# A change to a kernel

A Trainium2 kernel in Tile for eight cores. Each change is traced through the code before it is run; then its result is given, and at the end why.

## The inputs

From the reference program:

~~~python
kernel_name = 'mk_adj_preln_d2_adj_r2_700eb2'
~~~

The reference program's inputs, by name, type and shape, before any split over the cores:

~~~text
x: bfloat16 [6144, 128]
adj: bfloat16 [6144, 6144]
L0_gnn_u: bfloat16 [6144, 2]
L0_gnn_W1: bfloat16 [128, 128]
L0_gnn_b1: bfloat16 [128]
L0_gnn_W2: bfloat16 [128, 128]
L0_gnn_b2: bfloat16 [128]
L0_gnn_Wg: bfloat16 [256, 128]
L0_gnn_bg: bfloat16 [128]
L0_gnn_Wn: bfloat16 [128, 2]
L0_gnn_bn: bfloat16 [2]
L0_gnn_g_in: bfloat16 [128]
L0_gnn_b_in: bfloat16 [128]
L0_gnn_g_out: bfloat16 [128]
L0_gnn_b_out: bfloat16 [128]
L1_gnn_W: bfloat16 [128, 128]
L1_gnn_b: bfloat16 [128]
L1_gnn_a_s: bfloat16 [128, 1]
L1_gnn_a_r: bfloat16 [128, 1]
~~~

## The kernel

This version passes the check below.

~~~python
import heapq
from concourse import mybir
import concourse.bass as bass
A = mybir.AluOpType
F = mybir.ActivationFunctionType
BF = mybir.dt.bfloat16
F32 = mybir.dt.float32
R8 = ("core_a", "core_b", "hbm")
NT = 6
NJ = 48
HW = 132
NA = 4
def input_shard_spec():
    return {"adj": (R8, None), "x": (R8, None), "L0_gnn_u": (R8, None)}
def row(ap):
    return ap.rearrange("(o d) -> o d", o=1)
def col(ap):
    return ap.rearrange("(d o) -> d o", o=1)
def kernel(tc, ins, outs):
    nc = tc.nc
    V, S, T, G, SP = nc.vector, nc.scalar, nc.tensor, nc.gpsimd, nc.sync
    adj, out = ins["adj"], outs[0]
    groups = [list(range(8))]
    with tc.sbuf_pool(name="const", bufs=1) as cp, tc.sbuf_pool(name="big", bufs=1) as big, \
            tc.sbuf_pool(name="ep", bufs=2) as ep, tc.sbuf_pool(name="l1", bufs=3) as l1:
        def kt(shape, dt, name):
            return cp.tile(shape, dt, name=name)
        AT = big.tile([128, NT, NJ, 128], BF, name="AT")
        NM = big.tile([128, NT, NJ, 128], BF, name="NM")
        zall = big.tile([128, 8 * NT * 128], BF, name="zall")
        zv = zall[:].rearrange("p (r t d) -> p r t d", r=8, t=NT)
        hall = [big.tile([128, 8, NA, HW], BF, name="hallA"), big.tile([128, 8, NT - NA, HW], BF, name="hallB")]
        hmine = kt([128, NT, HW], BF, "hmine")
        zmine = kt([128, NT, 128], BF, "zmine")
        scr = NM[:, 2:4, :, :].rearrange("p a j q -> p (a j q)")
        pos = [0]
        def sc(dims, dt):
            n = 1
            for d in dims:
                n *= d
            w = n * (2 if dt == F32 else 1)
            ap = scr[:, pos[0]:pos[0] + w]
            pos[0] += w
            assert pos[0] <= 2 * NJ * 128
            if dt == F32:
                ap = ap.bitcast(F32)
            if len(dims) == 2:
                ap = ap.rearrange("p (a b) -> p a b", a=dims[0])
            return ap
        xb = sc([NT, 128], BF)
        ub = kt([128, NT, 2], BF, "ub")
        gin = sc([128], BF)
        bin_ = sc([128], BF)
        wnb = sc([128, 2], BF)
        bnr = kt([128, 2], BF, "bnr")
        SP.dma_start(out=xb, in_=ins["x"][:, :].rearrange("(t p) d -> p t d", p=128))
        SP.dma_start(out=ub[:], in_=ins["L0_gnn_u"][:, :].rearrange("(t p) d -> p t d", p=128))
        SP.dma_start(out=wnb, in_=ins["L0_gnn_Wn"][:, :].partition_broadcast(128))
        SP.dma_start(out=gin, in_=ins["L0_gnn_g_in"][:].partition_broadcast(128))
        SP.dma_start(out=bin_, in_=ins["L0_gnn_b_in"][:].partition_broadcast(128))
        SP.dma_start(out=bnr[:], in_=ins["L0_gnn_bn"][:].partition_broadcast(128))
        w1 = sc([128], BF)
        SP.dma_start(out=w1, in_=ins["L0_gnn_W1"][:, :])
        an = [NM[:, 4, :, :], NM[:, 5, :, :]]
        SP.dma_start(out=an[0], in_=adj[0:128, :].rearrange("p (j q) -> p j q", q=128))
        w2 = sc([128], BF)
        wg = sc([2, 128], BF)
        wl = sc([128], BF)
        asr = kt([128, 2], BF, "asr")
        bl1 = kt([128, 1], BF, "bl1")
        brow = kt([1, 4, 128], BF, "brow")
        gout = kt([128, 128], BF, "gout")
        bout = sc([128], BF)
        for k, nm in enumerate(("L0_gnn_b1", "L0_gnn_bg", "L0_gnn_b2", "L1_gnn_b")):
            SP.dma_start(out=brow[:, k, :], in_=row(ins[nm][:]))
        SP.dma_start(out=w2, in_=ins["L0_gnn_W2"][:, :])
        SP.dma_start(out=wg, in_=ins["L0_gnn_Wg"][:, :].rearrange("(k p) d -> p k d", p=128))
        SP.dma_start(out=wl, in_=ins["L1_gnn_W"][:, :])
        SP.dma_start(out=an[1], in_=adj[128:256, :].rearrange("p (j q) -> p j q", q=128))
        SP.dma_start(out=asr[:, 0:1], in_=ins["L1_gnn_a_r"][:, :])
        SP.dma_start(out=asr[:, 1:2], in_=ins["L1_gnn_a_s"][:, :])
        SP.dma_start(out=bl1[:], in_=col(ins["L1_gnn_b"][:]))
        SP.dma_start(out=gout[:], in_=ins["L0_gnn_g_out"][:].partition_broadcast(128))
        SP.dma_start(out=bout, in_=ins["L0_gnn_b_out"][:].partition_broadcast(128))
        ident = kt([128, 128], BF, "ident")
        ones = kt([128, 128], BF, "ones")
        mhalf = kt([128, NT], F32, "mhalf")
        zrow = kt([1, 400], BF, "zrow")
        G.memset(mhalf[:], -0.5)
        G.memset(ident[:], 0.0)
        G.affine_select(out=ident[:], in_=ident[:], compare_op=A.not_equal, fill=1.0, base=0,
                        pattern=[[-1, 128]], channel_multiplier=1)
        G.memset(ones[:], 1.0)
        G.memset(zrow[:], 0.0)
        G.memset(hmine[:, :, 131:132], 0.0)
        pv_ = tc.psum_pool(name="pv", bufs=1)
        pv = pv_.__enter__()
        pe_ = tc.psum_pool(name="pe", bufs=2)
        pe = pe_.__enter__()
        ph_ = tc.psum_pool(name="ph", bufs=1)
        ph = ph_.__enter__()
        pn_ = tc.psum_pool(name="pn", bufs=1)
        pn = pn_.__enter__()
        def rstd(dst, var_ap, n):
            V.tensor_scalar(out=dst, in0=var_ap, scalar1=1e-5, scalar2=None, op0=A.add)
            return G.tensor_tensor(out=dst, in0=dst, in1=mhalf[:, 0:n], op=A.pow)
        def stats(src, n, st, mv, rs):
            for t in range(n):
                V.bn_stats(out=st[:, t, :], in_=src[:, t, :])
            for t in range(n):
                V.bn_aggr(out=mv[:, t, :], in_=st[:, t, :])
            return rstd(rs, mv[:, 0:n, 1], n)
        def warm(n, pw=None):
            pw = pw or pe.tile([128, 384], F32, name="pq")
            for k in range(n):
                T.matmul(pw[:], lhsT=ones[:], rhs=ones[:, None, :].to_broadcast([128, 3, 128]), start=True, stop=True)
            return pw
        pw = warm(32)
        wk = lambda n, shape: kt([128] + shape, F32, n)
        uc = wk("uc", [NT, 2])
        gd = wk("gd", [NT])
        cb = wk("cb", [4])
        st1, mv1, rs1, nm1 = wk("st1", [NT, 6]), wk("mv1", [NT, 2]), wk("rs1", [NT]), wk("nm1", [NT])
        st2, mv2, rs2 = wk("st2", [NT, 6]), wk("mv2", [NT, 2]), wk("rs2", [NT])
        dot, gate = wk("dot", [NT]), wk("gate", [NT])
        gateb = kt([128, NT], BF, "gateb")
        h = sc([NT, 128], F32)
        hb = kt([128, NT, 128], BF, "hb")
        xn = sc([NT, 128], BF)
        wd = sc([128], F32)
        wdg = sc([128], F32)
        junk = sc([128], F32)
        V.tensor_scalar(out=uc[:], in0=ub[:], scalar1=1e-10, scalar2=1.0, op0=A.max, op1=A.min)
        S.activation(out=uc[:], in_=uc[:], func=F.Ln)
        V.tensor_scalar(out=uc[:], in0=uc[:], scalar1=-1.0, scalar2=1e-10, op0=A.mult, op1=A.add)
        S.activation(out=uc[:], in_=uc[:], func=F.Ln)
        hv = [slice(0, 3), slice(3, 6)]
        for s_ in hv:
            stats(xb[:, s_, :], 3, st1[:, s_, :], mv1[:, s_, :], rs1[:, s_])
        V.tensor_tensor(out=wd, in0=wnb[:, :, 1], in1=wnb[:, :, 0], op=A.subtract)
        V.scalar_tensor_tensor(out=wdg, in0=wd, scalar=1.0, in1=gin, op0=A.mult, op1=A.mult, accum_out=cb[:, 0:1])
        V.scalar_tensor_tensor(out=junk, in0=wd, scalar=1.0, in1=bin_, op0=A.mult, op1=A.mult, accum_out=cb[:, 1:2])
        for s_ in hv:
            V.scalar_tensor_tensor(out=nm1[:, s_], in0=mv1[:, s_, 0], scalar=-1.0, in1=rs1[:, s_], op0=A.mult, op1=A.mult)
            for t in range(s_.start, s_.stop):
                S.activation(out=h[:, t, :], in_=xb[:, t, :], func=F.Relu, scale=rs1[:, t:t + 1], bias=nm1[:, t:t + 1])
        V.tensor_tensor(out=gd[:], in0=uc[:, :, 1], in1=uc[:, :, 0], op=A.subtract)
        V.tensor_tensor(out=cb[:, 2:3], in0=bnr[:, 0:1], in1=bnr[:, 1:2], op=A.subtract)
        V.tensor_tensor(out=cb[:, 2:3], in0=cb[:, 2:3], in1=cb[:, 1:2], op=A.subtract)
        V.tensor_scalar(out=gd[:], in0=gd[:], scalar1=cb[:, 2:3], scalar2=None, op0=A.add)
        V.tensor_scalar(out=cb[:, 3:4], in0=cb[:, 0:1], scalar1=-1.0, scalar2=None, op0=A.mult)
        for s_ in hv:
            hold = stats(h[:, s_, :], 3, st2[:, s_, :], mv2[:, s_, :], rs2[:, s_])
            for t in range(s_.start, s_.stop):
                V.scalar_tensor_tensor(out=junk, in0=h[:, t, :], scalar=1.0, in1=wdg, op0=A.mult, op1=A.mult,
                                       accum_out=dot[:, t:t + 1])
            V.scalar_tensor_tensor(out=dot[:, s_], in0=mv2[:, s_, 0], scalar=cb[:, 3:4], in1=dot[:, s_],
                                   op0=A.mult, op1=A.add)
        for s_ in hv:
            V.tensor_tensor(out=dot[:, s_], in0=dot[:, s_], in1=rs2[:, s_], op=A.mult)
            V.tensor_tensor(out=gate[:, s_], in0=dot[:, s_], in1=gd[:, s_], op=A.is_gt)
            for t in range(s_.start, s_.stop):
                V.tensor_scalar(out=xn[:, t, :], in0=h[:, t, :], scalar1=mv2[:, t, 0:1], scalar2=rs2[:, t:t + 1],
                                op0=A.subtract, op1=A.mult)
            V.tensor_tensor(out=xn[:, s_, :], in0=xn[:, s_, :], in1=gin[:, None, :].to_broadcast([128, 3, 128]), op=A.mult)
            V.tensor_tensor(out=xn[:, s_, :], in0=xn[:, s_, :], in1=bin_[:, None, :].to_broadcast([128, 3, 128]), op=A.add)
            for t in range(s_.start, s_.stop):
                V.tensor_scalar(out=zmine[:, t, :], in0=xn[:, t, :], scalar1=gate[:, t:t + 1], scalar2=None, op0=A.mult)
        tc.hold_ready_signals(groups, hold.ins)
        with tc.collective(replica_groups=groups, shared_outs=[zall[:]], sems=1) as cc:
            inc = cc.remote_dma_broadcast_einops(zv, zmine[:], remote_sem=cc.sems[0],
                                                 repeat="R p t d -> S p R t d")
            cc.wait_inc(cc.sems[0], inc, acquire=[zall[:]])
        rhs1 = kt([128, 3, 128], BF, "rhs1")
        rhs2 = kt([128, 3, 128], BF, "rhs2")
        rb = kt([1, 3, 128], BF, "rb")
        wcat = kt([128, 130], BF, "wcat")
        wsb = kt([128, 128], BF, "wsb")
        bcat = kt([1, 130], BF, "bcat")
        sb0 = kt([128, 1], F32, "sb0")
        xnT = kt([128, NT, 128], BF, "xnT")
        gbc = kt([128, NT, 128], BF, "gbc")
        x1 = kt([128, NT, 128], F32, "x1")
        for k, c1, c2 in ((0, 0.5, -0.5), (2, 0.5, 0.5)):
            G.tensor_scalar(out=rhs1[:, k, :], in0=w1, scalar1=c1, scalar2=None, op0=A.mult)
            G.tensor_scalar(out=rhs2[:, k, :], in0=w2, scalar1=c2, scalar2=None, op0=A.mult)
        G.tensor_copy(out=rhs1[:, 1, :], in_=wg[:, 0, :])
        G.tensor_copy(out=rhs2[:, 1, :], in_=wg[:, 1, :])
        G.tensor_tensor(out=x1[:], in0=xb, in1=bout[:, None, :].to_broadcast([128, NT, 128]), op=A.add)
        G.tensor_tensor(out=rb[:, 0, :], in0=brow[:, 0, :], in1=brow[:, 2, :], op=A.subtract)
        G.tensor_scalar(out=rb[:, 0, :], in0=rb[:, 0, :], scalar1=0.5, scalar2=None, op0=A.mult)
        G.tensor_copy(out=rb[:, 1, :], in_=brow[:, 1, :])
        G.tensor_tensor(out=rb[:, 2, :], in0=brow[:, 0, :], in1=brow[:, 2, :], op=A.add)
        G.tensor_scalar(out=rb[:, 2, :], in0=rb[:, 2, :], scalar1=0.5, scalar2=None, op0=A.mult)
        G.memset(wcat[:, 128:129], 0.0)
        G.memset(bcat[:, 128:129], 1.0)
        G.tensor_copy(out=bcat[:, 0:128], in_=brow[:, 3, :])
        S.copy(out=hb[:], in_=h)
        V.tensor_copy(out=gateb[:], in_=gate[:])
        with tc.psum_pool(name="ptr", bufs=2) as ptr:
            def nat(it):
                for b in range(6):
                    pt = ptr.tile([128, 8, 128], BF, name="ptr")
                    for k in range(8):
                        T.transpose(pt[:, k, :], an[it][:, b * 8 + k, :], ident[:])
                    if it == 0 and b < 4 or b % 2:
                        S.copy(out=AT[:, it, b * 8:b * 8 + 8, :], in_=pt[:])
                    else:
                        V.tensor_copy(out=AT[:, it, b * 8:b * 8 + 8, :], in_=pt[:])
            nat(0)
            pt = ptr.tile([128, 8, 128], BF, name="ptr")
            for t in range(NT):
                T.transpose(pt[:, t, :], xn[:, t, :], ident[:])
            T.transpose(pt[:, 6, :], wl, ident[:])
            V.tensor_copy(out=xnT[:], in_=pt[:, 0:NT, :])
            V.tensor_copy(out=wcat[:, 0:128], in_=pt[:, 6, :])
            nat(1)
            for half in range(2):
                pg = pe.tile([128, 384], F32, name="pq")
                for t in range(3):
                    T.matmul(pg[:, t * 128:(t + 1) * 128], lhsT=gateb[:, 3 * half + t:3 * half + t + 1].to_broadcast([128, 128]),
                             rhs=ident[:], start=True, stop=True)
                S.copy(out=gbc[:, 3 * half:3 * half + 3, :], in_=pg[:])
            pa = pe.tile([128, 384], F32, name="pq")
            T.matmul(pa[:, 0:2], lhsT=wl, rhs=asr[:], start=True, stop=True)
            T.matmul(pa[:, 2:3], lhsT=bl1[:].to_broadcast([128, 128]), rhs=asr[:, 1:2], start=True, stop=True)
            T.matmul(pa[0:1, 4:5], lhsT=bl1[:], rhs=asr[:, 0:1], start=True, stop=True)
            S.copy(out=wcat[:, 129:130], in_=pa[:, 0:1])
            S.copy(out=wsb[:], in_=pa[:, 1:2].to_broadcast([128, 128]))
            S.copy(out=sb0[:], in_=pa[:, 2:3])
            S.copy(out=bcat[:, 129:130], in_=pa[0:1, 4:5])
        pacc_ = tc.psum_pool(name="pacc", bufs=1)
        pacc = pacc_.__enter__()
        sbc = kt([128, NT, 128], BF, "sbc")
        s025 = kt([128, NT, 128], BF, "s025")
        stf, mvf, rsf = wk("stf", [NT, 6]), wk("mvf", [NT, 2]), wk("rsf", [NT])
        stg, mvg, rsg = wk("stg", [NT, 6]), wk("mvg", [NT, 2]), wk("rsg", [NT])
        def negmask(it):
            for q in range(6):
                js = slice(8 * q, 8 * q + 8)
                V.tensor_scalar(out=NM[:, it, js, :], in0=AT[:, it, js, :], scalar1=0.0, scalar2=-1.0, op0=A.is_gt, op1=A.add)
                yield 0.55
        vt = pv.tile([128, 4, 128], F32, name="vt")
        pneg = []
        n_det = 3 * NJ
        det = [0]
        def nat5():
            for it in range(2, NT - 1):
                SP.dma_start_transpose(out=AT[:, it, :, :], in_=adj[it * 128:(it + 1) * 128, :])
            SP.dma_start(out=an[1], in_=adj[640:768, :].rearrange("p (j q) -> p j q", q=128))
            yield 22.7
            for b in range(6):
                pt = pn.tile([128, 8, 128], BF, name="pn")
                for k in range(8):
                    T.transpose(pt[:, k, :], an[1][:, b * 8 + k, :], ident[:])
                S.copy(out=AT[:, 5, b * 8:b * 8 + 8, :], in_=pt[:])
                yield 0.9
            pneg.append(pn.tile([128, 8, 128], BF, name="pn")[:, 0:2, :].rearrange("p a b -> p (a b)").bitcast(F32))
        def detect(n):
            for _ in range(n):
                k = det[0]
                det[0] += 1
                T.matmul(pneg[0], lhsT=NM[:, k // NJ, k % NJ, :], rhs=AT[:, k // NJ, k % NJ, :], start=(k == 0),
                         stop=(k == n_det - 1))
        def layer0(t):
            v2 = vt[:, t % 2, :]
            pq = pe.tile([128, 384], F32, name="pq")
            T.matmul(pq[:], lhsT=ones[0:1, :], rhs=rb[:], start=True, stop=False)
            T.matmul(pq[:, 256:384], lhsT=ident[:], rhs=hb[:, t, :], start=False, stop=False)
            T.matmul(pq[:], lhsT=xnT[:, t, :], rhs=rhs1[:], start=False, stop=False)
            for j in range(NJ):
                T.matmul(v2, lhsT=zv[:, j // NT, j % NT, :], rhs=AT[:, t, j, :], start=(j == 0), stop=(j == NJ - 1))
                if j % 8 == 7:
                    yield 0.53
            v2b = ep.tile([128, 128], BF, name="v2b")
            th = ep.tile([128, 128], F32, name="th")
            f = ep.tile([128, 128], F32, name="f")
            y = ep.tile([128, 128], F32, name="y")
            h1 = ep.tile([128, 128], BF, name="h1")
            h1T = ep.tile([128, 128], BF, name="h1T")
            V.tensor_tensor(out=v2b[:], in0=v2, in1=gbc[:, t, :], op=A.mult)
            yield 0.35
            T.matmul(pq[:], lhsT=v2b[:], rhs=rhs2[:], start=False, stop=True)
            yield 0.4
            S.activation(out=th[:], in_=pq[:, 128:256], func=F.Tanh, scale=0.5)
            yield 0.35
            V.tensor_tensor(out=f[:], in0=th[:], in1=pq[:, 0:128], op=A.mult)
            yield 0.33
            V.tensor_tensor(out=f[:], in0=f[:], in1=pq[:, 256:384], op=A.add)
            yield 0.33
            V.bn_stats(out=stf[:, t, :], in_=f[:])
            yield 0.33
            V.bn_aggr(out=mvf[:, t, :], in_=stf[:, t, :])
            yield 0.2
            rstd(rsf[:, t:t + 1], mvf[:, t:t + 1, 1], 1)
            V.scalar_tensor_tensor(out=y[:], in0=f[:], scalar=mvf[:, t, 0:1], in1=gout[:], op0=A.subtract, op1=A.mult)
            yield 0.85
            V.scalar_tensor_tensor(out=x1[:, t, :], in0=y[:], scalar=rsf[:, t:t + 1], in1=x1[:, t, :], op0=A.mult, op1=A.add)
            yield 0.33
            V.bn_stats(out=stg[:, t, :], in_=x1[:, t, :])
            yield 0.33
            V.bn_aggr(out=mvg[:, t, :], in_=stg[:, t, :])
            yield 0.2
            pows.append(rstd(rsg[:, t:t + 1], mvg[:, t:t + 1, 1], 1))
            yield 0.85
            V.tensor_scalar(out=h1[:], in0=x1[:, t, :], scalar1=mvg[:, t, 0:1], scalar2=rsg[:, t:t + 1], op0=A.subtract, op1=A.mult)
            yield 0.4
            p = ph.tile([128, 512], F32, name="ph")
            hT = p[:, 448:512].bitcast(BF)
            T.transpose(hT, h1[:], ident[:])
            yield 0.3
            V.tensor_scalar(out=h1T[:], in0=hT, scalar1=0.0, scalar2=None, op0=A.max)
            yield 0.3
            T.matmul(p[:, 0:130], lhsT=ones[0:1, :], rhs=bcat[:], start=True, stop=False)
            T.matmul(p[:, 0:130], lhsT=h1T[:], rhs=wcat[:], start=False, stop=True)
            T.matmul(p[:, 256:384], lhsT=wsb[:], rhs=h1T[:], start=True, stop=True)
            yield 0.5
            S.copy(out=hmine[:, t, 0:130], in_=p[:, 0:130])
            S.activation(out=sbc[:, t, :], in_=p[:, 256:384], func=F.Identity, bias=sb0[:])
            yield 0.35
            V.tensor_tensor(out=hmine[:, t, 130:131], in0=p[:, 129:130], in1=hmine[:, t, 129:130], op=A.subtract)
            yield 0.25
            V.tensor_scalar(out=s025[:, t, :], in0=sbc[:, t, :], scalar1=0.25, scalar2=None, op0=A.mult)
            done.append(t)
        done = []
        quiet = [0]
        pows = []
        def exchange(dst, src):
            with tc.collective(replica_groups=groups, shared_outs=[dst], sems=1) as cc:
                inc = cc.remote_dma_broadcast_einops(dst, src, remote_sem=cc.sems[0], repeat="R p t d -> S p R t d")
                cc.wait_inc(cc.sems[0], inc, acquire=[dst])
        rneg = [kt([128, 8, NA], F32, "rnegA"), kt([128, 8, NT - NA], F32, "rnegB")]
        rpos = [kt([128, 8, NA], F32, "rposA"), kt([128, 8, NT - NA], F32, "rposB")]
        def rvec(g):
            V.tensor_tensor(out=rpos[g][:], in0=hall[g][:, :, :, 129], in1=hall[g][:, :, :, 130], op=A.add)
            V.tensor_scalar(out=rneg[g][:], in0=rpos[g][:], scalar1=-1.0, scalar2=None, op0=A.mult)
            V.tensor_scalar(out=rpos[g][:], in0=rpos[g][:], scalar1=1.25, scalar2=None, op0=A.mult)
        acc = [pacc.tile([128, 3, 129], F32, name="acc%d" % g) for g in range(2)]
        for g in range(2):
            T.matmul(acc[g][:], lhsT=zrow[:, 0:128], rhs=zrow[:, 0:387], start=True, stop=False, skip_group_check=True)
        class Chunk:
            def __init__(self, n, jts, i0, ni, pc):
                self.jts, self.i0, self.ni, self.w, self.pc, self.nj = jts, i0, ni, ni * 128, pc, len(jts)
                self.m = zall[:, (n % 6) * 1024:(n % 6) * 1024 + 1024]
                self.sl = slice(i0, i0 + ni)
                self.m4 = self.m.rearrange("p (b a q) -> p b a q", a=ni, b=self.nj)
                self.m3 = self.m.rearrange("p (b c) -> p b c", b=self.nj)
            def jcol(self, k):
                g, r, t = self.jts[k]
                return r * NT + NA * g + t
            def scores(self):
                for k, (g, r, t) in enumerate(self.jts):
                    V.tensor_scalar(out=self.m4[:, k], in0=sbc[:, self.sl, :], scalar1=rneg[g][:, r, t:t + 1],
                                    scalar2=rpos[g][:, r, t:t + 1], op0=A.max, op1=A.add)
            def add(self):
                sv = s025[:, self.sl, :].rearrange("p a q -> p (a q)")
                for eng, lo, hi in ((G, 0, self.pc), (V, self.pc, self.w)):
                    eng.tensor_tensor(out=self.m3[:, :, lo:hi], in0=self.m3[:, :, lo:hi],
                                      in1=sv[:, None, lo:hi].to_broadcast([128, self.nj, hi - lo]), op=A.add)
            def mult(self):
                k = 0
                while k < self.nj:
                    e = k + 1
                    while e < self.nj and self.jcol(e) == self.jcol(e - 1) + 1:
                        e += 1
                    j0 = self.jcol(k)
                    V.tensor_tensor(out=self.m4[:, k:e], in0=self.m4[:, k:e],
                                    in1=AT[:, self.sl, j0:j0 + e - k, :].rearrange("p a b q -> p b a q"), op=A.mult)
                    k = e
            def expo(self):
                self.p = l1.tile([128, 1024], BF, name="p", bufs=4)
                S.activation(out=self.p[:], in_=self.m, func=F.Exp, scale=0.8)
            def pe(self, last):
                p4 = self.p[:].rearrange("p (b a q) -> p b a q", a=self.ni, b=self.nj)
                for k, (g, r, t0) in enumerate(self.jts):
                    rhs = hall[g][:, r, t0, 0:129]
                    for a in range(self.ni):
                        t = self.i0 + a
                        T.matmul(acc[t // 3][:, t % 3, :], lhsT=NM[:, t, self.jcol(k), :], rhs=rhs, start=False,
                                 stop=False, skip_group_check=True)
                        T.matmul(acc[t // 3][:, t % 3, :], lhsT=p4[:, k, a, :], rhs=rhs, start=False,
                                 stop=last and k == self.nj - 1, skip_group_check=True)
        om = lambda t: zmine[:, t, :] if t < NA else hmine[:, t, 0:128]
        rd, okd = wk("rd", [NT]), wk("okd", [NT])
        negs = wk("negs", [40])
        bad = wk("bad", [4])
        D_LO, D_HI = 0.04, 1e30
        def finish(ts):
            for t in ts:
                V.reciprocal(out=rd[:, t:t + 1], in_=acc[t // 3][:, t % 3, 128:129])
                V.scalar_tensor_tensor(out=om(t), in0=acc[t // 3][:, t % 3, 0:128], scalar=rd[:, t:t + 1],
                                       in1=x1[:, t, :], op0=A.mult, op1=A.add)
        def check_rows(t0, t1):
            for a, b in ((t0, min(t1, 3)), (max(t0, 3), t1)):
                if a < b:
                    D = acc[a // 3][:, a % 3:a % 3 + b - a, 128]
                    V.tensor_scalar(out=okd[:, a:b], in0=D, scalar1=D_HI, scalar2=None, op0=A.is_le)
                    V.scalar_tensor_tensor(out=okd[:, a:b], in0=D, scalar=D_LO, in1=okd[:, a:b], op0=A.is_ge, op1=A.mult)
        def send(g):
            i0, ni, w, src = ((0, NA, 128, zmine[:, 0:NA, :]), (NA, NT - NA, HW, hmine[:, NA:NT, :]))[g]
            ov = NM[:, g, :, :].rearrange("p a b -> p (a b)")[:, 0:8 * ni * w].rearrange("p (r t d) -> p r t d", r=8, t=ni)
            exchange(ov, src)
            orow = out[:, :].rearrange("(r t p) d -> p r t d", r=8, p=128)
            for t in range(ni):
                SP.dma_start(out=orow[:, :, i0 + t, :], in_=ov[:, :, t, 0:128])
            return ov
        def negscan(k):
            t, j = 3 + k // 12, (k % 12) * 4
            S.activation(out=vt[:], in_=AT[:, t, j:j + 4, :], func=F.Relu, scale=-1.0, accum_out=negs[:, k:k + 1])
        def neg_flag():
            V.scalar_tensor_tensor(out=vt[:, 0, :], in0=pneg[0], scalar=1.0, in1=ident[:], op0=A.mult, op1=A.mult,
                                   accum_out=negs[:, 36:37])
            V.tensor_reduce(out=bad[:, 0:1], in_=negs[:, 0:37], axis=mybir.AxisListType.X, op=A.add)
            V.tensor_scalar(out=bad[:, 0:1], in0=bad[:, 0:1], scalar1=0.0, scalar2=None, op0=A.is_gt)
            V.tensor_scalar(out=bad[:, 0:1], in0=bad[:, 0:1], scalar1=-1.0, scalar2=None, op0=A.mult)
        def row_flag():
            V.tensor_reduce(out=bad[:, 1:2], in_=okd[:], axis=mybir.AxisListType.X, op=A.add)
            V.tensor_scalar(out=hmine[:, NA:NT, 128], in0=bad[:, 1:2].to_broadcast([128, 2]), scalar1=bad[:, 0:1],
                            scalar2=float(NT), op0=A.add, op1=A.not_equal)
        def fallback():
            flat = lambda ap: ap.rearrange("p a j q -> p (a j q)")
            X = flat(NM[:, 2:4]).bitcast(F32).rearrange("p (j q) -> p j q", q=128)
            tmp = flat(NM[:, 4:5]).bitcast(F32)
            U = tmp[:, 0:1024].rearrange("p (j q) -> p j q", q=128)
            M1 = tmp[:, 1024:2048].rearrange("p (j q) -> p j q", q=128)
            rall = tmp[:, 2048:2096]
            mx = tmp[:, 2112:2240]
            mrow = tmp[:, 2240:2241]
            mxb = tmp[:, 2304:2368].bitcast(BF)
            dg = tmp[:, 2368:2432].bitcast(BF)
            pb = NM[:, 5]
            rv = rall.rearrange("p (r t) -> p r t", t=NT)
            for g, sl in ((0, slice(0, NA)), (1, slice(NA, NT))):
                V.tensor_scalar(out=rv[:, :, sl], in0=rneg[g][:], scalar1=-1.0, scalar2=None, op0=A.mult)
            pm, pT = fps[:, 0:128], fps[:, 256:320].bitcast(BF)
            for t in range(NT):
                for q in range(6):
                    js = slice(8 * q, 8 * q + 8)
                    V.tensor_tensor(out=U, in0=sbc[:, t, None, :].to_broadcast([128, 8, 128]),
                                    in1=rall[:, js, None].to_broadcast([128, 8, 128]), op=A.add)
                    V.scalar_tensor_tensor(out=U, in0=U, scalar=0.2, in1=U, op0=A.mult, op1=A.max)
                    V.tensor_tensor(out=U, in0=U, in1=AT[:, t, js, :], op=A.mult)
                    V.tensor_scalar(out=M1, in0=AT[:, t, js, :], scalar1=0.0, scalar2=-1.0, op0=A.is_gt, op1=A.add)
                    V.scalar_tensor_tensor(out=U, in0=M1, scalar=1.0, in1=U, op0=A.add, op1=A.mult)
                    V.scalar_tensor_tensor(out=X[:, js, :], in0=M1, scalar=9e15, in1=U, op0=A.mult, op1=A.add)
                V.tensor_reduce(out=mx, in_=X.rearrange("p j q -> p q j"), axis=mybir.AxisListType.X, op=A.max)
                V.tensor_copy(out=mxb, in_=mx)
                T.transpose(pT, mxb, ident[:])
                V.tensor_reduce(out=mrow, in_=pT, axis=mybir.AxisListType.X, op=A.max)
                V.tensor_scalar(out=dg, in0=ident[:], scalar1=mrow, scalar2=None, op0=A.mult)
                T.matmul(pm, lhsT=ones[:], rhs=dg, start=True, stop=True)
                V.tensor_tensor(out=X, in0=X, in1=pm[:, None, :].to_broadcast([128, NJ, 128]), op=A.subtract)
                S.activation(out=pb, in_=X, func=F.Exp)
                for j in range(NJ):
                    r, tt = j // NT, j % NT
                    rhs = hall[0][:, r, tt, 0:129] if tt < NA else hall[1][:, r, tt - NA, 0:129]
                    T.matmul(acc[t // 3][:, t % 3, :], lhsT=pb[:, j, :], rhs=rhs, start=(j == 0), stop=(j == NJ - 1),
                             skip_group_check=True)
                finish([t])
        specs = [([(0, r, t0), (0, r, t0 + 1)], 0, NA, 352) for r in range(8) for t0 in (0, 2)]
        specs += [([(1, r, 0), (1, r, 1)], 0, NA, 352) for r in range(8)]
        n1 = len(specs)
        specs += [([(0, r, t) for t in range(4)], NA, 2, 216) for r in range(8)]
        specs += [([(1, r + e, t) for e in range(2) for t in range(2)], NA, 2, 216) for r in range(0, 8, 2)]
        n2 = len(specs)
        LAG = 2
        heap = []
        def at(time, gen):
            heapq.heappush(heap, (time, len(heap) + order[0], gen))
            order[0] += 100
        order = [0]
        chunks = []
        def attention():
            for s_ in range(n2 + LAG):
                if s_ < n2:
                    chunks.append(Chunk(s_, *specs[s_]))
                    chunks[s_].scores()
                    yield 0.4
                    chunks[s_].add()
                    yield 0.3
                c_ = s_ - LAG
                if c_ >= 0:
                    chunks[c_].mult()
                    yield 0.3
                    chunks[c_].expo()
                    detect(4 if c_ < 6 else 5 if c_ < 30 else 0)
                    for k in range(6 * (c_ - 6) // 5, 6 * (c_ - 5) // 5):
                        negscan(k) if k >= 0 else None
                    chunks[c_].pe(c_ in (n1 - 1, n2 - 1))
                    yield 0.5
                if c_ == n1 + 1:
                    finish(range(0, NA))
                    check_rows(0, NA)
                if c_ == n1 + 4:
                    send(0)
            neg_flag()
            finish(range(NA, NT))
            check_rows(NA, NT)
            row_flag()
        def slow(gen, skip, factor):
            for k, dt in enumerate(gen):
                yield dt if k < skip else dt * factor
        for t, start, f in ((0, 30.0, 1.0), (1, 33.3, 1.0), (2, 36.7, 1.0), (3, 42.0, 1.0), (4, 47.5, 1.0), (5, 56.0, 1.4)):
            at(start, slow(layer0(t), 6, f))
        for t, start, f in ((0, 31.0, 1.0), (1, 36.5, 1.0), (2, 41.0, 1.0), (3, 46.5, 1.0), (4, 66.0, 4.0), (5, 80.0, 4.0)):
            at(start, slow(negmask(t), 0, f))
        at(30.0, nat5())
        def exch(g):
            while len(done) < (NA, NT)[g]:
                yield 0.1
            exchange(hall[g][:], hmine[:, (0, NA)[g]:(NA, NT)[g], :])
            quiet[0] = (0, 3)[g]
            yield (3.4, 9.0)[g]
            rvec(g)
        at(50.0, exch(0))
        at(56.5, attention())
        at(60.0, exch(1))
        with tc.manual_schedule():
            while heap:
                time, o, gen = heapq.heappop(heap)
                try:
                    dt = next(gen)
                    heapq.heappush(heap, (time + dt, o, gen))
                except StopIteration:
                    pass
            assert det[0] == n_det, det
            ovb = send(1)
            fps = ph.tile([128, 512], F32, name="ph")
            flg = kt([128, 8], BF, "flg")
            flag = kt([1, 1], mybir.dt.int32, "flag")
            V.tensor_copy(out=flg[:], in_=ovb[:, :, 0, 128])
            T.matmul(fps[0:1, 400:408], lhsT=ones[:, 0:1], rhs=flg[:], start=True, stop=True)
            V.tensor_reduce(out=bad[0:1, 2:3], in_=fps[0:1, 400:408], axis=mybir.AxisListType.X, op=A.max)
            V.tensor_scalar(out=flag[:], in0=bad[0:1, 2:3], scalar1=0.0, scalar2=None, op0=A.is_gt)
        redo = nc.values_load(flag[0:1, 0:1], min_val=0, max_val=1)
        with tc.If(redo > 0):
            fallback()
            send(0)
            send(1)
        for c in (pacc_, pn_, ph_, pe_, pv_):
            c.__exit__(None, None, None)
~~~

## The check

Each version is built for the chip and then run in the instruction-level simulator with its race detector on. The run must end, and the outputs must be finite and agree with the reference within bounds. A version can fail by a data race, a semaphore race, a deadlock, NaN or inf, wrong values, a read of memory that it has not written, or a refusal by the build. The simulator fills memory that was never written with NaN and refuses most reads of bytes that still belong to an earlier tile. Tile gives a tile its slot at its first write; tiles of one tag take their slots in the order in which the code first writes them, while other ready work may be reordered; a deadlock over slots is found when the kernel is built.

## Change 1, to the kernel above

~~~diff
--- before.py
+++ after.py
@@ -203,6 +203,8 @@
                     pt = ptr.tile([128, 8, 128], BF, name="ptr")
                     for k in range(8):
                         T.transpose(pt[:, k, :], an[it][:, b * 8 + k, :], ident[:])
+                    if it == 1:
+                        warm(2, pw)
                     if it == 0 and b < 4 or b % 2:
                         S.copy(out=AT[:, it, b * 8:b * 8 + 8, :], in_=pt[:])
                     else:
@@ -237,9 +239,11 @@
         stg, mvg, rsg = wk("stg", [NT, 6]), wk("mvg", [NT, 2]), wk("rsg", [NT])
         def negmask(it):
             for q in range(6):
+                if it > 3 and q:
+                    yield 'none', 0.0, 2.0
                 js = slice(8 * q, 8 * q + 8)
                 V.tensor_scalar(out=NM[:, it, js, :], in0=AT[:, it, js, :], scalar1=0.0, scalar2=-1.0, op0=A.is_gt, op1=A.add)
-                yield 0.55
+                yield 'V', 0.335, 0.0
         vt = pv.tile([128, 4, 128], F32, name="vt")
         pneg = []
         n_det = 3 * NJ
@@ -248,13 +252,14 @@
             for it in range(2, NT - 1):
                 SP.dma_start_transpose(out=AT[:, it, :, :], in_=adj[it * 128:(it + 1) * 128, :])
             SP.dma_start(out=an[1], in_=adj[640:768, :].rearrange("p (j q) -> p j q", q=128))
-            yield 22.7
+            yield 'SP', 0.0, 22.7
             for b in range(6):
                 pt = pn.tile([128, 8, 128], BF, name="pn")
                 for k in range(8):
                     T.transpose(pt[:, k, :], an[1][:, b * 8 + k, :], ident[:])
+                yield 'PE', 0.53, 0.2
                 S.copy(out=AT[:, 5, b * 8:b * 8 + 8, :], in_=pt[:])
-                yield 0.9
+                yield 'S', 0.9, -0.5
             pneg.append(pn.tile([128, 8, 128], BF, name="pn")[:, 0:2, :].rearrange("p a b -> p (a b)").bitcast(F32))
         def detect(n):
             for _ in range(n):
@@ -271,7 +276,7 @@
             for j in range(NJ):
                 T.matmul(v2, lhsT=zv[:, j // NT, j % NT, :], rhs=AT[:, t, j, :], start=(j == 0), stop=(j == NJ - 1))
                 if j % 8 == 7:
-                    yield 0.53
+                    yield 'PE', 0.53, 0
             v2b = ep.tile([128, 128], BF, name="v2b")
             th = ep.tile([128, 128], F32, name="th")
             f = ep.tile([128, 128], F32, name="f")
@@ -279,47 +284,47 @@
             h1 = ep.tile([128, 128], BF, name="h1")
             h1T = ep.tile([128, 128], BF, name="h1T")
             V.tensor_tensor(out=v2b[:], in0=v2, in1=gbc[:, t, :], op=A.mult)
-            yield 0.35
+            yield 'V', 0.2, 0.13
             T.matmul(pq[:], lhsT=v2b[:], rhs=rhs2[:], start=False, stop=True)
-            yield 0.4
+            yield 'PE', 0.2, 0.2
             S.activation(out=th[:], in_=pq[:, 128:256], func=F.Tanh, scale=0.5)
-            yield 0.35
+            yield 'S', 0.16, 0.16
             V.tensor_tensor(out=f[:], in0=th[:], in1=pq[:, 0:128], op=A.mult)
-            yield 0.33
+            yield 'V', 0.2, 0.13
             V.tensor_tensor(out=f[:], in0=f[:], in1=pq[:, 256:384], op=A.add)
-            yield 0.33
+            yield 'V', 0.2, 0.13
             V.bn_stats(out=stf[:, t, :], in_=f[:])
-            yield 0.33
+            yield 'V', 0.2, 0.13
             V.bn_aggr(out=mvf[:, t, :], in_=stf[:, t, :])
-            yield 0.2
+            yield 'V', 0.08, 0.13
             rstd(rsf[:, t:t + 1], mvf[:, t:t + 1, 1], 1)
             V.scalar_tensor_tensor(out=y[:], in0=f[:], scalar=mvf[:, t, 0:1], in1=gout[:], op0=A.subtract, op1=A.mult)
-            yield 0.85
+            yield 'V', 0.33, 0.4
             V.scalar_tensor_tensor(out=x1[:, t, :], in0=y[:], scalar=rsf[:, t:t + 1], in1=x1[:, t, :], op0=A.mult, op1=A.add)
-            yield 0.33
+            yield 'V', 0.26, 0.13
             V.bn_stats(out=stg[:, t, :], in_=x1[:, t, :])
-            yield 0.33
+            yield 'V', 0.2, 0.13
             V.bn_aggr(out=mvg[:, t, :], in_=stg[:, t, :])
-            yield 0.2
+            yield 'V', 0.08, 0.13
             pows.append(rstd(rsg[:, t:t + 1], mvg[:, t:t + 1, 1], 1))
-            yield 0.85
+            yield 'V', 0.07, 0.75
             V.tensor_scalar(out=h1[:], in0=x1[:, t, :], scalar1=mvg[:, t, 0:1], scalar2=rsg[:, t:t + 1], op0=A.subtract, op1=A.mult)
-            yield 0.4
+            yield 'V', 0.26, 0.13
             p = ph.tile([128, 512], F32, name="ph")
             hT = p[:, 448:512].bitcast(BF)
             T.transpose(hT, h1[:], ident[:])
-            yield 0.3
+            yield 'PE', 0.07, 0.2
             V.tensor_scalar(out=h1T[:], in0=hT, scalar1=0.0, scalar2=None, op0=A.max)
-            yield 0.3
+            yield 'V', 0.13, 0.13
             T.matmul(p[:, 0:130], lhsT=ones[0:1, :], rhs=bcat[:], start=True, stop=False)
             T.matmul(p[:, 0:130], lhsT=h1T[:], rhs=wcat[:], start=False, stop=True)
             T.matmul(p[:, 256:384], lhsT=wsb[:], rhs=h1T[:], start=True, stop=True)
-            yield 0.5
+            yield 'PE', 0.33, 0.2
             S.copy(out=hmine[:, t, 0:130], in_=p[:, 0:130])
             S.activation(out=sbc[:, t, :], in_=p[:, 256:384], func=F.Identity, bias=sb0[:])
-            yield 0.35
+            yield 'S', 0.41, 0.15
             V.tensor_tensor(out=hmine[:, t, 130:131], in0=p[:, 129:130], in1=hmine[:, t, 129:130], op=A.subtract)
-            yield 0.25
+            yield 'V', 0.07, 0.13
             V.tensor_scalar(out=s025[:, t, :], in0=sbc[:, t, :], scalar1=0.25, scalar2=None, op0=A.mult)
             done.append(t)
         done = []
@@ -336,8 +341,6 @@
             V.tensor_scalar(out=rneg[g][:], in0=rpos[g][:], scalar1=-1.0, scalar2=None, op0=A.mult)
             V.tensor_scalar(out=rpos[g][:], in0=rpos[g][:], scalar1=1.25, scalar2=None, op0=A.mult)
         acc = [pacc.tile([128, 3, 129], F32, name="acc%d" % g) for g in range(2)]
-        for g in range(2):
-            T.matmul(acc[g][:], lhsT=zrow[:, 0:128], rhs=zrow[:, 0:387], start=True, stop=False, skip_group_check=True)
         class Chunk:
             def __init__(self, n, jts, i0, ni, pc):
                 self.jts, self.i0, self.ni, self.w, self.pc, self.nj = jts, i0, ni, ni * 128, pc, len(jts)
@@ -475,19 +478,18 @@
                 if s_ < n2:
                     chunks.append(Chunk(s_, *specs[s_]))
                     chunks[s_].scores()
-                    yield 0.4
+                    yield 'V', 0.65, 0
                     chunks[s_].add()
-                    yield 0.3
+                    yield 'V', 0.24 if chunks[s_].pc else 0.6, 0
                 c_ = s_ - LAG
                 if c_ >= 0:
                     chunks[c_].mult()
-                    yield 0.3
+                    yield 'V', 0.6, 0
                     chunks[c_].expo()
                     detect(4 if c_ < 6 else 5 if c_ < 30 else 0)
                     for k in range(6 * (c_ - 6) // 5, 6 * (c_ - 5) // 5):
                         negscan(k) if k >= 0 else None
                     chunks[c_].pe(c_ in (n1 - 1, n2 - 1))
-                    yield 0.5
                 if c_ == n1 + 1:
                     finish(range(0, NA))
                     check_rows(0, NA)
@@ -497,30 +499,47 @@
             finish(range(NA, NT))
             check_rows(NA, NT)
             row_flag()
-        def slow(gen, skip, factor):
-            for k, dt in enumerate(gen):
-                yield dt if k < skip else dt * factor
-        for t, start, f in ((0, 30.0, 1.0), (1, 33.3, 1.0), (2, 36.7, 1.0), (3, 42.0, 1.0), (4, 47.5, 1.0), (5, 56.0, 1.4)):
-            at(start, slow(layer0(t), 6, f))
-        for t, start, f in ((0, 31.0, 1.0), (1, 36.5, 1.0), (2, 41.0, 1.0), (3, 46.5, 1.0), (4, 66.0, 4.0), (5, 80.0, 4.0)):
-            at(start, slow(negmask(t), 0, f))
-        at(30.0, nat5())
+        free = dict(PE=30.0, V=30.0, S=30.0, SP=0.0, none=0.0)
+        start_c = [False]
+        def keep_warm():
+            while not start_c[0]:
+                if free["PE"] <= now[0] + 0.05:
+                    for _ in range(4):
+                        T.matmul(acc[1][:, 0, 0:128], lhsT=ones[:], rhs=ones[:], start=True, stop=True, skip_group_check=True)
+                    yield 'PE', 0.27, 0.1
+                else:
+                    yield 'none', 0.0, 0.2
         def exch(g):
             while len(done) < (NA, NT)[g]:
-                yield 0.1
+                yield 'none', 0.0, 0.1
             exchange(hall[g][:], hmine[:, (0, NA)[g]:(NA, NT)[g], :])
             quiet[0] = (0, 3)[g]
-            yield (3.4, 9.0)[g]
+            yield 'none', 0.0, (4.5, 8.0)[g]
             rvec(g)
+            if g == 0:
+                yield 'V', 0.4, 0.2
+                start_c[0] = True
+                for k in range(2):
+                    T.matmul(acc[k][:], lhsT=zrow[:, 0:128], rhs=zrow[:, 0:387], start=True, stop=False, skip_group_check=True)
+                at(now[0], attention())
+        now = [0.0]
+        for t, start in enumerate((31.0, 31.1, 36.0, 41.8, 47.4, 55.5)):
+            at(start, layer0(t))
+        for t, start in ((0, 31.0), (1, 34.0), (2, 37.5), (3, 43.5), (4, 66.0), (5, 70.0)):
+            at(start, negmask(t))
+        at(30.0, nat5())
+        at(30.5, keep_warm())
         at(50.0, exch(0))
-        at(56.5, attention())
         at(60.0, exch(1))
         with tc.manual_schedule():
             while heap:
                 time, o, gen = heapq.heappop(heap)
+                now[0] = time
                 try:
-                    dt = next(gen)
-                    heapq.heappush(heap, (time + dt, o, gen))
+                    eng, dur, lat = next(gen)
+                    begin = max(time, free[eng])
+                    free[eng] = begin + dur if eng != "none" else 0.0
+                    heapq.heappush(heap, (begin + dur + lat, o, gen))
                 except StopIteration:
                     pass
             assert det[0] == n_det, det
~~~

### Trace

1. Hunks in order.
 - `nat`: two `warm(2, pw)` matmuls per block when `it == 1`; PSUM pool `pe`, tag `pq`.
 - `negmask`, `nat5`, `layer0`: yields become `(engine, duration, latency)`. `nat5` now also yields between its transposes into `pn` and its `S.copy` into `AT[:, 5]`.
 - The two `zrow` matmuls that open `acc` leave their old place.
 - `attention`: new yields, last `yield 0.5` dropped.
 - Driver: `slow` removed; `free`, `start_c`, `keep_warm` (PE writes to `acc[1]`) added; `exch(0)` opens `acc` and starts `attention`; start times change (`layer0(5)` from 56.0 to 55.5); the loop uses `begin = max(time, free[eng])`.

2. `warm(2, pw)`. Tag `pq` has 2 slots. `pw` was first written by `warm(32)`; the next `pq` tile is `pg`, after `nat(1)` in code. Does `pw` lose its slot before these writes? No: its last access now lies in `nat(1)`, `pg` half 0 takes the other slot, and half 1 follows `pw` on the tensor queue. Nothing reads `pw`. Operands are the bf16 `ones`, and 384 fp32 is 1536 bytes, inside one bank. Closed.

3. Yields. Every remaining generator yields three fields: `negmask`, `nat5`, `layer0`, `attention`, `exch`, `keep_warm`. Keys `PE`, `V`, `S`, `SP`, `none` all exist in `free`. Heap ties: the second field is `len(heap) + order[0]` with steps of 100, so no two entries share it and generators are never compared. `now` is assigned before any generator runs. Closed.

4. `keep_warm` and `acc`. Can a warming matmul land after the accumulators are opened? `start_c[0] = True` and both `zrow` matmuls run in one resume of `exch(0)`, and `keep_warm` tests `start_c[0]` before each batch. Later the opener `start=True` covers 387 columns (1548 bytes) of each bank. The Trainium skill's PSUM page says such a matmul clears the bits of the whole bank for the quadrants written and overwrites, and that matmuls complete in program order. The earlier ones leave nothing. `attention` is pushed after the opener, so every `pe()` comes later. Closed.

5. Detection counts. n1 = 24, n2 = 36. `detect` issues 6·4 + 24·5 = 144 = `n_det`. First trip is at `s_` = 2. `negmask(0..3)` start by 43.5 and are emitted well before it. `negmask(4)` and `(5)` start at 66 and 70 and take about 12 each, before chunk 24. `negscan` begins at `c_` = 6, long after `layer0(5)` should have used `vt`. Closed.

6. Does the new emission order let a reader of `AT[:, 5]` pass its writer? The only writer is `S.copy(out=AT[:, 5, b * 8:b * 8 + 8, :], in_=pt[:])` in `nat5`; the DMA transposes fill planes 2 to 4 and `nat` fills 0 and 1. The first reader is `layer0(5)`: `rhs=AT[:, t, j, :]`, eight values of j per resume. There is no gate between the two generators; only the modelled times order them, and `manual_schedule` surrounds the emission. A read traced ahead of the write is not a dependency on that write.

7. `nat5` resumes at 30 + 22.7 = 52.7. Per block: transposes, `'PE', 0.53, 0.2`, copy, `'S', 0.9, -0.5`, so 0.73 from transposes to copy and 1.13 per block at best. Without contention the copies are emitted at 53.43, 54.56, 55.69, 56.82, 57.95, 59.08. `layer0(5)` emits groups at 55.5, 56.03, 56.56, 57.09, 57.62, 58.15. Group 4 at 57.62 precedes copy 4 at 57.95, and group 5 at 58.15 precedes copy 5 at 59.08. The old model placed copies at 52.7 + 0.9b, the last at 57.2, and groups at 56.0 + 0.53q: safe.

8. That ignores contention on `free["PE"]`, which slows both. Between 52.7 and 55.5 `keep_warm` takes PE in pieces of 0.27 and delays blocks 0 to 2 by a total D, roughly 0.1 to 0.6. Block 2 then holds PE until 55.49 + D. Group 0, popped at 55.5, runs to 56.02 + D. Block 3 is popped at 56.09 + D, just after group 1 at 56.02 + D, so it starts at 56.55 + D and its copy is emitted at 57.28 + D.

9. Group 2 is popped at 56.55 + D and ends at 57.61 + D. Group 3 is popped then: copy 3 is already emitted, so that trip is legal. Block 4 is popped at 57.68 + D, behind group 3, starts at 58.14 + D, and its copy is emitted at 58.87 + D. Group 4 is popped at 58.14 + D, before copy 4. Group 5 is popped at 58.67 + D, before copy 5. D cancels.

10. Could other PE users rescue the order? The gap of `nat5` off PE is 0.2 + 0.4 = 0.6 against a group of 0.53, so it gets one turn per two groups. A queued piece of at least 0.07 from `layer0(4)` (its transpose or its last matmuls, near 56 to 58) can give one extra turn. For copy 5 to precede group 5, block 5 must start before group 4, which needs two such slips in the right windows. `keep_warm` cannot enter while a block or group is queued ahead, because it requires `free["PE"] <= now[0] + 0.05`. Contention on S only delays the copies further. A rescue is possible but narrow.

11. `pneg[0]` must exist before the first `detect`. `layer0(3)` finishes near 52.5, `exch(0)` waits 4.5 and then 0.6, so `attention` starts near 57.7 and reaches `detect` 3.27 later at the earliest, about 61.0 plus V contention. `nat5` appends `pneg` near 61. The margin is thin; an overrun would stop the build with an index error, but V contention from `layer0(5)` tends to hold `attention` back.

12. PSUM banks: `pv` 1, `pe` 2, `ph` 1, `pn` 1, `pacc` 2, seven in all. The split `pn` write and copy stay in one generator's order, so the single slot rotates. Closed.

13. Ranking: the likeliest fault is step 9, where the matmuls of `layer0(5)` for j = 32 to 47 are emitted before the copies that first write those bytes of `AT[:, 5]`. Those bytes have no earlier writer, so the read would find never-written memory, with NaN as its content. The index error of step 11 is a lesser possibility. The forecast is a read of unwritten memory, with doubt left because the modelled times near 56 to 59 depend on the phase of `keep_warm` and on `layer0(4)`.

Verdict before the run: it reads memory that it has not written, or goes out of bounds (chance of passing: 36 in 100).

### Result

The version deadlocked.

~~~text
concourse.bass_interp.DeadlockException: Deadlock detected!
Tile pq_632 (needed by I-633, InstMatmult from kernel.py::273) is waiting for a slot of tag 'pq' (without tag= or offset=, a tile's tag is its name) of pool 'pe' (bufs=2); all of that tag's slots are held by pq_524, pq_537.
If the tiles on a line above must be live at the same time, raise bufs= for their tag or give some of them another tag.
Core 0, ins I-634, InstMatmult from kernel.py::274 deadlocked waiting for instruction I-633, InstMatmult from kernel.py::273 to start in instruction I-634
Core 0, ins I-635, InstMatmult from kernel.py::275 deadlocked waiting for instruction I-633, InstMatmult from kernel.py::273 to start in instruction I-635
Core 0, ins I-635, InstMatmult from kernel.py::275 deadlocked waiting for instruction I-634, InstMatmult from kernel.py::274 to start in instruction I-635
Core 0, ins I-636, InstMatmult from kernel.py::277 deadlocked waiting for instruction I-635, InstMatmult from kernel.py::275 to start in instruction I-636
Core 0, ins I-637, InstMatmult from kernel.py::277 deadlocked waiting for instruction I-636, InstMatmult from kernel.py::277 to start in instruction I-637
Core 0, ins I-638, InstMatmult from kernel.py::277 deadlocked waiting for instruction I-637, InstMatmult from kernel.py::277 to start in instruction I-638
Core 0, ins I-642, InstMatmult from kernel.py::277 deadlocked waiting for instruction I-641, InstMatmult from kernels/tile_own_9
~~~

## Trying a fix

`pq_632`, wanted by I-633 (line 273), finds both slots held by `pq_524` and `pq_537`, of `layer0(0)` and `layer0(1)`. Their starts, 31.0 and 31.1, share PE: twelve groups of 0.53 take 6.36, so at 36.0 `layer0(2)` is emitted before either `rhs2` matmul. Those queue behind I-633. The message is cut after I-642. Hidden behind it: interleaved `start=True` groups share the bank of `vt`, and a later one resets the earlier sum. Elsewhere modelled times alone also guard `AT[:, 5]`, `zall` (overwritten by chunks while `layer0(5)` reads `zv`), `pneg`, `vt` against `negscan`, `rneg[1]` and `ph`. The repair here orders emission by progress; shifted start times would stay dependent on contention, so counters gate these places.

~~~diff
--- before.py
+++ after.py
@@ -249,4 +249,5 @@
         n_det = 3 * NJ
         det = [0]
+        cnt = dict(sum=0, term=0, copy=0, read=0, vec=0)
         def nat5():
             for it in range(2, NT - 1):
@@ -260,4 +261,5 @@
                 yield 'PE', 0.53, 0.2
                 S.copy(out=AT[:, 5, b * 8:b * 8 + 8, :], in_=pt[:])
+                cnt["copy"] += 1
                 yield 'S', 0.9, -0.5
             pneg.append(pn.tile([128, 8, 128], BF, name="pn")[:, 0:2, :].rearrange("p a b -> p (a b)").bitcast(F32))
@@ -269,4 +271,6 @@
                          stop=(k == n_det - 1))
         def layer0(t):
+            while cnt["sum"] < t or cnt["term"] < t - 1:
+                yield 'none', 0.0, 0.1
             v2 = vt[:, t % 2, :]
             pq = pe.tile([128, 384], F32, name="pq")
@@ -275,6 +279,9 @@
             T.matmul(pq[:], lhsT=xnT[:, t, :], rhs=rhs1[:], start=False, stop=False)
             for j in range(NJ):
+                while t == 5 and cnt["copy"] <= j // 8:
+                    yield 'none', 0.0, 0.1
                 T.matmul(v2, lhsT=zv[:, j // NT, j % NT, :], rhs=AT[:, t, j, :], start=(j == 0), stop=(j == NJ - 1))
                 if j % 8 == 7:
+                    cnt["read"] += t == 5
                     yield 'PE', 0.53, 0
             v2b = ep.tile([128, 128], BF, name="v2b")
@@ -285,4 +292,5 @@
             h1T = ep.tile([128, 128], BF, name="h1T")
             V.tensor_tensor(out=v2b[:], in0=v2, in1=gbc[:, t, :], op=A.mult)
+            cnt["sum"] += 1
             yield 'V', 0.2, 0.13
             T.matmul(pq[:], lhsT=v2b[:], rhs=rhs2[:], start=False, stop=True)
@@ -293,4 +301,5 @@
             yield 'V', 0.2, 0.13
             V.tensor_tensor(out=f[:], in0=f[:], in1=pq[:, 256:384], op=A.add)
+            cnt["term"] += 1
             yield 'V', 0.2, 0.13
             V.bn_stats(out=stf[:, t, :], in_=f[:])
@@ -309,4 +318,6 @@
             pows.append(rstd(rsg[:, t:t + 1], mvg[:, t:t + 1, 1], 1))
             yield 'V', 0.07, 0.75
+            while len(done) < t:
+                yield 'none', 0.0, 0.1
             V.tensor_scalar(out=h1[:], in0=x1[:, t, :], scalar1=mvg[:, t, 0:1], scalar2=rsg[:, t:t + 1], op0=A.subtract, op1=A.mult)
             yield 'V', 0.26, 0.13
@@ -477,4 +488,7 @@
             for s_ in range(n2 + LAG):
                 if s_ < n2:
+                    while (cnt["read"] <= min(s_, 5) or s_ == LAG and not pneg
+                           or s_ > 7 and cnt["sum"] < NT or s_ > 15 and cnt["vec"] < 2):
+                        yield 'none', 0.0, 0.1
                     chunks.append(Chunk(s_, *specs[s_]))
                     chunks[s_].scores()
@@ -517,4 +531,5 @@
             yield 'none', 0.0, (4.5, 8.0)[g]
             rvec(g)
+            cnt["vec"] += 1
             if g == 0:
                 yield 'V', 0.4, 0.2
~~~

Each `layer0` now starts after the previous sum is read and after the `pq` of two layers back is read, so a slot is free and no start bit falls inside an open sum. Chunks follow the reads of `zall`, and group 1 chunks follow `rvec(1)`. The waits form no cycle: layers wait on earlier layers or `nat5`, attention on both. Bank and detection counts are unchanged. The remaining risk is a race or slot order in a later part that the deadlock hid. Chance of passing: 82 in 100.

The patched version passed the check.

The run confirms that the patch cures the deadlock for the check; the patched version was not run on a chip. It gives up the interleaved sums of `layer0(0)` and `layer0(1)`. The shared start bits in `vt` and the gates on `AT[:, 5]`, `zall`, `pneg`, `negscan`, `rneg[1]` and `ph` were not tested alone, so they are not proven necessary. Attention also waits on `rvec(1)` in `exch(1)`, which waits only on the layers, so this adds no cycle. The `negmask` generators still precede the chunks that read their planes by modelled time only.

## Why change 1 failed

The rule that decides the case comes from the check's text and the code: a tile takes its slot at its first write, and that write can never get one if each holder of a slot still needs an instruction queued behind it. Here these are the two `rhs2` matmuls, for which the last reads of `pq` on the vector engine wait. Under `manual_schedule` emission order is queue order. Before the change, the starts 30.0, 33.3 and 36.7 protected these lines, since layer 0 emitted its last `pq` read before layer 2 began.

On a chip. The build stops while the instructions are being ordered, so no program exists and nothing reaches a chip.

The trace in hindsight. Step 2 followed `pq` only as far as `pg`, and step 12 counted banks and closed the pools; no step carried the two `pq` slots into `layer0`. What was assumed is that three layers never overlap there. In the passing kernel, layer 0's final `pq` add falls near 34.6, before layer 2.

Step 12's claim about `pn` stands, but `ph` was not traced: the tails of layers 0 and 1 would start closer together in the heap than the 1.62 or more that a `ph` tile stays open, so they would likely collide on its single slot too (not run). Nor did any step ask which start bits clear the shared bank of `vt`.

Steps 7 to 10 forecast an early read of `AT[:, 5]`, and step 11 named an index error as a lesser risk. The patched version gates both places, so its run neither confirms nor refutes them. In step 9 the time of group 5 is wrong: group 4, popped at 58.14 + D, waits for block 4 until 58.67 + D and ends at 59.20 + D, when group 5 is popped. Copy 5 is still later, so the order forecast there is unchanged. Step 13 ranked late faults over one met near 36.

To carry over. When a change alters the start times or engine model that fixes emission order under `manual_schedule`, list for each tag how many tiles are open at every first write, and check that, for at least one holder of a slot, no remaining access queues behind the write that needs the slot or waits for work that does.
